# A change to a kernel

A Trainium2 kernel in raw Bass. Each change is traced through the code before it is run; then its result is given, and at the end why.

## The inputs

The reference program's inputs, by name, type and shape:

~~~text
x: float32 [128, 64, 128]
ctx_1024: float32 [128, 64, 128]
mask_1x1xSxS2_if1: int32 [1, 1, 64, 64]
mask_BxS2_if1: int32 [128, 64]
g_xattn: float32 [4]
g_ffn: float32 [4]
L0_xattn_Wq: float32 [128, 128]
L0_xattn_Wk: float32 [128, 128]
L0_xattn_Wv: float32 [128, 128]
L0_xattn_Wp: float32 [128, 128]
L0_xattn_bp: float32 [128]
L0_ffn_ln_gamma: float32 [128]
L0_ffn_ln_beta: float32 [128]
L0_ffn_router_w: float32 [8, 128]
L0_ffn_gate_up_w: float32 [8, 768, 128]
L0_ffn_down_w: float32 [8, 128, 384]
L0_ffn_shared_gate_up_w: float32 [256, 128]
L0_ffn_shared_down_w: float32 [128, 128]
L1_xattn_Wq: float32 [128, 128]
L1_xattn_bq: float32 [128]
L1_xattn_Wk: float32 [128, 128]
L1_xattn_bk: float32 [128]
L1_xattn_Wv: float32 [128, 128]
L1_xattn_bv: float32 [128]
L1_xattn_Wo: float32 [128, 128]
L1_xattn_bo: float32 [128]
L1_ffn_gate_w: float32 [8, 128]
L1_ffn_gate_b: float32 [8]
L1_ffn_rms_w: float32 [8]
L1_ffn_w1: float32 [8, 128, 256]
L1_ffn_b1: float32 [8, 256]
L1_ffn_w2: float32 [8, 256, 128]
L1_ffn_b2: float32 [8, 128]
L2_xattn_w_q: float32 [128, 128]
L2_xattn_w_k: float32 [128, 128]
L2_xattn_w_v: float32 [128, 128]
L2_xattn_w_o: float32 [128, 128]
L2_ffn_weight: float32 [128, 128]
L2_ffn_bias: float32 [128]
L3_xattn_Wq: float32 [16, 128, 8]
L3_xattn_bq: float32 [16, 8]
L3_xattn_Wk: float32 [16, 128, 8]
L3_xattn_bk: float32 [16, 8]
L3_xattn_Wv: float32 [16, 128, 8]
L3_xattn_bv: float32 [16, 8]
L3_xattn_Wo: float32 [128, 128]
L3_xattn_bo: float32 [128]
L3_ffn_router_w: float32 [8, 128]
L3_ffn_w1: float32 [8, 512, 128]
L3_ffn_b1: float32 [8, 512]
L3_ffn_w2: float32 [8, 128, 512]
L3_ffn_b2: float32 [8, 128]
~~~

## The kernel

This version passes the check below. Parts that the changes do not touch are left out, as marked.

~~~python
from contextlib import ExitStack
import numpy as np
import concourse.bass as bass
from concourse import mybir
F32 = mybir.dt.float32
F16 = mybir.dt.float16
BF16 = mybir.dt.bfloat16
F8 = mybir.dt.float8e4
I32 = mybir.dt.int32
ALU = mybir.AluOpType
ACT = mybir.ActivationFunctionType
AX = mybir.AxisListType.X
# ... lines 13 to 15 left out
TOK = BATCH * SEQ
TILES = TOK // P
LT = 4
CW = LT * P
CHUNKS = TILES // LT
NP = CHUNKS + 1
NK = CHUNKS + 2
NS = TILES + 2
NT = TILES + 1
# ... lines 25 to 30 left out
K0 = 4
# ... lines 32 to 38 left out
GT = 8
NG = TILES // GT
# ... lines 41 to 50 left out
def program(nc, a, out):
    xg = nc.dram_tensor("xg", (XROWS, XW), F32, kind="Internal").ap()
    yg = nc.dram_tensor("yg", (YROWS, D), F32, kind="Internal").ap()
    with ExitStack() as ctx:
# ... lines 55 to 62 left out
        x_sb = sb("x_sb", [P, (TILES + LT) * D])
# ... lines 64 to 98 left out
        rows = sb("rows", [1, 4, D])
# ... lines 100 to 133 left out
        tokc = sb("tokc", [P, TILES])
# ... lines 135 to 140 left out
        msel = sb("msel", [P, NG, 2, GT, E], BF16)
# ... lines 142 to 145 left out
        mpos = sb("mpos", [P, NG, 2, GT])
        posi = sb("posi", [P, NG, 2, GT], I32)
# ... lines 148 to 175 left out
        s_ps, s_max, s_sub, p_ok, t_ps, pt_ok, pv_ps, rd_ok, at_sb = map(
            sem, ("s_ps", "s_max", "s_sub", "p_ok", "t_ps", "pt_ok", "pv_ps", "rd_ok", "at_sb"))
# ... lines 178 to 200 left out
        CREDITED = [pt_ok, s_sub, t_ps, pv_ps, at_sb, y_ps, x_up, s_ps,
# ... lines 202 to 229 left out
        def _(sp):
# ... lines 231 to 234 left out
            x_tiles = x_sb[:, 0:TILES * D].rearrange("p (t d) -> p t d", d=D)
# ... lines 236 to 240 left out
            load(rows[:, :, :], a["rows"])
# ... lines 242 to 326 left out
            def experts(lay):
# ... lines 328 to 333 left out
                if lay == 0:
                    sp.wait_ge(m["sc_done"], 16 * 2 * TILES)
                else:
                    for k in range(4):
                        sp.wait_ge(m[f"sd{k}"], 16 * 2 * GT * (NG // 4))
# ... lines 339 to 371 left out
        def _(pool):
            e = pool
            for s in CREDITED:
                e.sem_inc(s, K0)
# ... lines 376 to 379 left out
            fill(x_sb[:, TILES * D:], 0.0)
# ... lines 381 to 406 left out
                e.tensor_tensor(dst, dst, cos, ALU.mult).then_inc(rope1, 1)
                rot = kv_rot[:, :].rearrange("p (a b) -> p a b", b=cos.shape[-1])
                e.tensor_tensor(rot, rot, sin, ALU.mult).then_inc(rope1, 1)
                e.wait_ge(rope1, val(i, u, 4, 2 * k + 2))
                e.tensor_tensor(dst, dst, rot, ALU.add).then_inc(done, 1)
            def rope_k(i, u):
                rope(i, u, 0, v3(kT[:, :], 8), cosk[:, :].rearrange("p (a b) -> p a b", a=1).broadcast_to([P, 8, SEQ]),
                     sink[:, :].rearrange("p (a b) -> p a b", a=1).broadcast_to([P, 8, SEQ]), kt_ok, 0)
            def rope_v(i, u):
                rot = v3(kv_rot[:, :], 8)
                e.wait_ge(q_ev, val(i, u, 5, 4))
                e.tensor_tensor(v3(v32[:, :], 8), v3(v32[:, :], 8),
                                cosv[:, :].rearrange("p (a b) -> p a b", a=1).broadcast_to([P, 8, SEQ]), ALU.mult).then_inc(rope1, 1)
                e.tensor_tensor(rot, rot, sinv[:, :].rearrange("p (a b) -> p a b", a=1).broadcast_to([P, 8, SEQ]), ALU.mult)\
                    .then_inc(rope1, 1)
                e.wait_ge(rope1, val(i, u, 4, 4))
                if i is not None or u >= 2:
                    e.wait_ge(pv_ps, val(i, u - 1, LT, K0))
                for par in range(2):
                    rows_ = slice(64 * par, 64 * par + 64)
                    m = e.tensor_tensor(v2[rows_, u % 2, :, :].rearrange("p t (x y) -> p (t x) y", y=32)[:, :, DH * par:DH * par + DH],
                                    v3(v32[rows_, :], 64), v3(kv_rot[rows_, :], 64), ALU.add)
                m.then_inc(v_ok, 1)
                e.wait_ge(v_ok, val(i, u, 1, 1))
            def x_bias(lay, i, u):
                if lay == 2:
                    return
                e.wait_ge(ln_xn, val(i, u, 1, ATT[lay] * NP + 1))
                e.tensor_tensor(v3(xs(i, u, 0, LT), LT), v3(xs(i, u, 0, LT), LT),
                                gbo[:, :].rearrange("p (a d) -> p a d", a=1).broadcast_to([P, LT, D]), ALU.add).then_inc(x_b, 1)
            def y_sum(i, u):
                m = MO[0]
                e.wait_ge(m[f"yi{u % 2}"], 16 * (u // 2 + 1) if i is None else i * 16 + 16 * (u // 2 + 1))
                e.tensor_tensor(yin[u % 2][:, :, 0, :], yin[u % 2][:, :, 0, :], yin[u % 2][:, :, 1, :], ALU.add)\
                    .then_inc(m["y2"], 1)
            def attention(lay):
                if lay == 0:
                    rope_k(None, 0)
                if lay == 1:
                    y_sum(None, 0)
                    y_sum(None, 1)
                ln(ATT[lay], None, 0)
                if lay == 0:
                    rope_v(None, 0)
                    rope_k(None, 1)
                ln(ATT[lay], None, 1)
                if lay != 2:
                    e.wait_ge(gb_ok, lay - lay // 3 + 1)
                def turn(i, u):
                    if lay == 0:
                        rope_v(i, u + 1)
                    if lay == 1 and u + 2 < CHUNKS:
                        y_sum(i, u + 2)
                    if i is not None or u + 2 <= CHUNKS:
                        ln(ATT[lay], i, u + 2)
                    x_bias(lay, i, u)
                    if lay == 0:
                        rope_k(i, u + 2)
                turn(None, 0)
                turn(None, 1)
                with e.Fori(0, (CHUNKS - 4) // 2) as i:
                    turn(i, 2)
                    turn(i, 3)
                turn(None, CHUNKS - 2)
                turn(None, CHUNKS - 1)
            def attention_routed(lay):
                m = MO[lay]
                def norm(c):
                    b = (c % 2) * LT
                    e.wait_ge(m["mv"], c + 1)
                    e.tensor_scalar(mrstd[:, 0, b:b + LT], mmv[:, b:b + LT, 1], EPS, None, ALU.add).then_inc(m["ve"], 1)
                    e.wait_ge(m["ve"], c + 1)
                    e.tensor_tensor(mrstd[:, 1, b:b + LT], mrstd[:, 0, b:b + LT],
                                    mhalf[:, 0:1].broadcast_to([P, LT]), ALU.pow).then_inc(m["rstd"], 1)
                def rows(c):
                    b = (c % 2) * LT
                    if c >= 8 and c % 2 == 0:
                        e.wait_ge(m[f"sd{c // 2 % 4}"], 16 * 2 * GT * (c // 8))
                    e.wait_ge(m["rstd"], c + 1)
                    for t in range(LT):
# ... lines 487 to 518 stand in the diff
                    e.wait_ge(zero_done, 16)
                def norm(g):
                    e.wait_ge(m["mv"], g + 1)
                    if g >= 2:
                        e.wait_ge(m["xn"], g - 1)
                    if lay == 0:
                        e.tensor_scalar(mrstd[:, g % 2, :], mmv[:, :, 1], 1.0 + EPS, EPS * EPS, ALU.mult, ALU.add)\
                            .then_inc(m["ve"], 1)
                    else:
                        e.tensor_scalar(mrstd[:, g % 2, :], mmv[:, :, 1], EPS, None, ALU.add).then_inc(m["ve"], 1)
                    e.wait_ge(m["ve"], g + 1)
                    e.tensor_tensor(mrstd[:, g % 2, :], mrstd[:, g % 2, :],
                                    mhalf[:, 0:1].broadcast_to([P, GT]), ALU.pow).then_inc(m["rstd"], 1)
                def scatter(g):
                    e.wait_ge(m["seq"], MSTEPS[lay] * (g + 1))
                    for c in range(2):
                        for t in range(GT):
                            e.indirect_dma_start(
                                out=xg, out_offset=bass.IndirectOffsetOnAxis(ap=posi[:, g, c, t:t + 1], axis=0),
                                in_=gio[:, g % 2, t, :], in_offset=None, bounds_check=XROWS - 1)\
                                .then_inc(m["sc_done"], 16)
                norm(0)
                for g in range(NG):
                    if g + 1 < NG:
                        norm(g + 1)
                    scatter(g)
            def route1(i, u):
                f = FF[1]
                e.wait_ge(f["r_seq"], val(i, u, RSTEPS[1], 3))
                e.tensor_tensor(rs[:, 1, :], rs[:, 0, :], eps1[:, :], ALU.add).then_inc(f["r_act"], 1)
                e.wait_ge(f["r_act"], val(i, u, 2, 1))
                e.tensor_tensor(rs[:, 2, :], rs[:, 1, :], mhalf[:, :], ALU.pow).then_inc(f["r_act"], 1)
            def feed_forward(lay):
                ln(FFP[lay], None, 0)
                if lay == 1:
                    route1(None, 0)
                with e.Fori(0, CHUNKS // 2) as i:
                    for u in range(2):
                        ln(FFP[lay], i, u + 1)
                        if lay == 1:
                            route1(i, u + 1)
            def results_out(lay):
                m = MO[lay]
                for j in range(NB):
                    e.wait_ge(m["y_ok"], j + 1)
                    b = j % WBUF
                    for t in range(2):
                        e.indirect_dma_start(out=yg, out_offset=bass.IndirectOffsetOnAxis(ap=yidx[:, b, t:t + 1], axis=0),
                                             in_=ysb[:, b, t, :], in_offset=None, bounds_check=YROWS - 1)\
                            .then_inc(m[f"ys{b}"], 16)
                for b in range(WBUF):
                    e.wait_ge(m[f"ys{b}"], 32 * (NB // WBUF))
            attention(0)
            barrier(e, 0)
            dispatch(0)
            barrier(e, 1)
            results_out(0)
            barrier(e, 2)
            attention(1)
            barrier(e, 3)
            feed_forward(1)
            barrier(e, 4)
            attention(2)
            barrier(e, 5)
            feed_forward(2)
            barrier(e, 6)
            attention_routed(3)
            barrier(e, 7)
            results_out(3)
            barrier(e, 8)
            for u in range(CHUNKS):
                y = yfin[u % 4]
                e.wait_ge(MO[3][f"yi{u % 4}"], 16 * (u // 4 + 1))
                e.tensor_tensor(y[:, :, 0, :], y[:, :, 0, :], y[:, :, 1, :], ALU.add).then_inc(MO[3]["y2"], 1)
        @block.scalar
        def _(act):
            e = act
            e.wait_ge(init, N_INIT)
            e.wait_ge(const_in, 16 * N_CONST)
            e.dma_start(xg[E * REGION:, :], a["pads"][E * SLOT:, :]).then_inc(zero_done, 16)
            e.activation(tg[:, :], tg[:, :], ACT.Tanh).then_inc(setup, 1)
            def xt(ph, i, u):
                n = val(i, u, 1, ph * NP + 1)
                e.wait_ge(xt_ps, n)
                if i is not None or u >= 2:
# ... lines 604 to 606 left out
                    else:
                        e.wait_ge(FF[1]["up_ps"], val(i, u - 1, sum(GROUPS[1]), K0))
# ... lines 609 to 614 left out
            def k_out(lay, i, u):
# ... lines 616 to 618 left out
                if i is not None or u >= 2:
                    e.wait_ge(s_ps, val(i, u - 1, LT, K0 + lay * NS))
# ... lines 621 to 626 left out
            def v_out(lay, i, u):
# ... lines 628 to 635 left out
                if i is not None or u >= 2:
                    e.wait_ge(pv_ps, val(i, u - 1, LT, K0 + lay * TILES))
# ... lines 638 to 642 left out
            def q_out(lay, i, u):
                if i is not None or u >= 2:
                    e.wait_ge(s_ps, val(i, u - 1, LT, K0 + lay * NS))
                kw = {} if lay in (0, 2) else {"bias": vec[:, (8 if lay == 1 else 9):(9 if lay == 1 else 10)]}
                q_use(lay, i, u, QUSES[lay] - 1, qT[:, u % 2, :], scale=ATTN_SCALE, **kw)
            def exps(lay, i, u, s):
                e.wait_ge(s_sub, val(i, u, LT, K0 + lay * NS + s + 1))
                e.activation(sc[:, s % 2], sc[:, s % 2], ACT.Exp).then_inc(p_ok, 1)
            def p_high(lay, i, u, s):
                e.wait_ge(t_ps, val(i, u, LT, K0 + lay * NT + s + 1))
                e.wait_ge(pv_ps, val(i, u, LT, K0 + lay * TILES + s - 1))
                e.activation(pT[:, s % 2, :], psT[:, :], ACT.Copy).then_inc(pt_ok, 1)
            def inverse(lay, i, u):
                e.wait_ge(pv_ps, val(i, u, LT, K0 + lay * TILES + LT))
                e.wait_ge(at_sb, val(i, u, 1, K0 + lay * CHUNKS))
# ... lines 658 to 761 left out
            def feed_forward(lay):
# ... lines 763 to 766 left out
                def block_act(i, u, hb):
                    n = u * nb + hb
                    e.wait_ge(f["up_ps"], val(i, u, nb, K0 + hb + 1))
                    e.wait_ge(f["dn_ps"], val(i, u, nb, K0 + hb - 3))
# ... lines 771 to 783 left out
            def dispatch(lay):
# ... lines 785 to 809 left out
                for g in range(NG):
# ... lines 811 to 892 left out
        def _(pe):
# ... lines 894 to 896 left out
            def ln_t(ph, i, u):
                n = val(i, u, 1, ph * NP + 1)
                e.wait_ge(ln_xn, n)
                if ph in ATT and (i is not None or u >= 4):
                    e.wait_ge(x_up, val(i, u - 4, 1, K0 + ATT.index(ph) * CHUNKS + 1))
# ... lines 902 to 929 left out
            def scores(lay, i, u, s):
# ... lines 931 to 934 left out
                e.wait_ge(s_sub, val(i, u, LT, K0 + lay * NS + s))
# ... lines 936 to 953 left out
            def p_turn(lay, i, u, s):
                e.wait_ge(p_ok, val(i, u, LT, lay * NS + s + 1))
                e.wait_ge(pt_ok, val(i, u, LT, lay * NT + s + K0))
# ... lines 957 to 959 left out
            def weigh(lay, i, u, s):
                b = u % 2
                if s == 0:
                    v_ready(e, lay, i, u)
                    e.wait_ge(at_sb, val(i, u, 1, lay * CHUNKS + K0))
                e.wait_ge(pt_ok, val(i, u, LT, lay * NT + s + 1 + K0))
# ... lines 966 to 977 left out
                m.then_inc(pv_ps, 1)
            def bias_row(lay):
# ... lines 980 to 984 left out
                e.matmul(psX[:, 0:D], ones[0:1, :], rows[0:1, lay, :], start=(lay == 0), stop=True).then_inc(gb_ps, 1)
                e.wait_ge(gb_ok, lay - lay // 3 + 1)
            def out_proj(lay, i, u):
                e.wait_ge(at_sb, val(i, u, 1, lay * CHUNKS + 1 + K0))
                if i is not None or u + 3 <= CHUNKS:
                    e.wait_ge(xt_sb, val(i, u + 3, 1, ATT[lay] * NP + 1))
                elif u >= 1:
                    e.wait_ge(x_up, val(i, u, 1, lay * CHUNKS + K0))
# ... lines 993 to 1030 left out
            def attention_routed(lay):
                m = MO[lay]
                def turn_x(i, u):
                    e.wait_ge(m["xn"], val(i, u, 1, -2))
                    e.wait_ge(x_up, val(i, min(u, CHUNKS + 1), 1, K0 + lay * CHUNKS - 1))
# ... lines 1036 to 1103 left out
                e.wait_ge(m["seq"], MSTEPS[lay] * (NG - 1) + 20)
# ... lines 1105 to 1114 left out
            def dispatch(lay):
# ... lines 1116 to 1159 left out
                for g in range(NG):
# ... lines 1161 to 1168 left out
                    if g + 1 < NG:
                        turn_x(g + 1, 0)
                        turn_x(g + 1, 1)
                e.wait_ge(m["seq"], MSTEPS[lay] * NG)
# ... lines 1173 to 1226 left out
            def feed_forward(lay):
                ph = FFP[lay]
                if lay == 2:
                    e.wait_ge(wq_ok, 8)
                    def quant_out(i, u):
                        e.wait_ge(q16_ok, val(i, u, 1, 1 + K0))
                        e.wait_ge(f16_ok, val(i, u, 1, K0))
# ... lines 1234 to 1244 left out
                def up(i, u, hb):
# ... lines 1246 to 1248 left out
                    e.wait_ge(f["act_ok"], val(i, u, nb, K0 + hb - 3))
                    e.matmul(psU[n % 4], w_ffn[:, hb * P:(hb + 1) * P], xT[:, u % 2, :], start=True, stop=True)\
                        .then_inc(f["up_ps"], 1)
                def down(i, u, hb):
                    n = u * nb + hb
                    y = psG[u % 2]
                    if hb == 0:
                        e.wait_ge(f["g_done"], val(i, u, 1, K0 - 1))
                    e.wait_ge(f["act_ok"], val(i, u, nb, K0 + hb + 1))
# ... lines 1258 to 1299 left out
        def _(dve):
# ... lines 1301 to 1346 left out
            def shift(lay, i, u, s):
                n = val(i, u, LT, lay * NS + s + 1)
                e.wait_ge(s_ps, val(i, u, LT, K0 + lay * NS + s + 1))
                e.wait_ge(t_ps, val(i, u, LT, K0 + lay * NT + s - 1))
# ... lines 1351 to 1354 left out
            def normalise(lay, i, u):
                e.wait_ge(rd_ok, val(i, u, 1, lay * CHUNKS + 1))
                e.wait_ge(y_ps, val(i, u, 1, K0 + lay * CHUNKS))
                e.tensor_tensor(aT[:, :], psO[:, :], rden[:, :], ALU.mult).then_inc(at_sb, 1)
            def x_update(lay, i, u):
                e.wait_ge(y_ps, val(i, u, 1, K0 + lay * CHUNKS + 1))
# ... lines 1361 to 1417 left out
            def attention_routed(lay):
# ... lines 1419 to 1427 left out
                def steps(g, first):
                    k = [MSTEPS[lay] * g + first]
# ... lines 1430 to 1516 left out
                for u in range(CHUNKS + 5):
# ... lines 1518 to 1521 left out
                    for s in range(LT):
# ... lines 1523 to 1545 left out
                        if s == 3:
# ... lines 1547 to 1550 left out
                            if u % 2 == 0 and 0 <= gn < NG:
# ... lines 1552 to 1562 left out
            def dispatch(lay):
# ... lines 1564 to 1670 left out
                for g in range(NG):
                    if g + 1 < NG:
# ... lines 1673 to 1680 left out
                    if g + 1 < NG:
# ... lines 1682 to 1721 left out
            def experts(lay):
# ... lines 1723 to 1732 left out
                def rows(j):
                    b = j % WBUF
                    flag, part = yflag[:, j % 2, 0, :], yflag[:, j % 2, 1, :]
                    e.wait_ge(m[f"xl{b}"], 16 * (j // WBUF + 1))
                    if j >= WBUF:
                        e.wait_ge(m[f"ys{b}"], 32 * (j // WBUF))
                    e.tensor_tensor(flag, xin[:, b, :, D], eb[:, 1, j:j + 1].broadcast_to([P, 2]), ALU.is_equal).then_inc(m["row"], 1)
                    e.wait_ge(m["row"], 4 * j + 1)
                    e.tensor_tensor(yidx[:, b, :], xin[:, b, :, D + 1], flag, ALU.subtract).then_inc(m["row"], 1)
                    e.tensor_tensor(part, xin[:, b, :, D + 2], flag, ALU.mult).then_inc(m["row"], 1)
                    e.wait_ge(m["row"], 4 * j + 3)
                    e.tensor_tensor(ygate[:, b, :], xin[:, b, :, D + 3], part, ALU.add).then_inc(m["row"], 1)
# ... lines 1745 to 1758 left out
                rows(0)
                for j in range(NB):
# ... lines 1761 to 1764 left out
                    if j + 1 < NB:
                        rows(j + 1)
                result(NB - 1)
            def gating(i, u, part):
                f, total = FF[1], RSTEPS[1]
                k = [{0: 0, 1: 3, 2: 7}[part]]
                first = [True]
                def step(fn, *args):
                    if not first[0]:
                        e.wait_ge(f["r_seq"], val(i, u, total, k[0]))
                    first[0] = False
# ... lines 1776 to 1798 left out
            def feed_forward(lay):
                ph = FFP[lay]
                if lay == 2:
                    def quantise(i, u):
                        if i is not None or u >= 2:
                            e.wait_ge(f_ps, val(i, u - 1, 1, K0))
# ... lines 1805 to 1812 left out
                    with e.Fori(0, CHUNKS // 2) as i:
                        for u in range(2):
                            ln_stats(i, u + 1)
                            e.wait_ge(f_ps, val(i, u, 1, 1 + K0))
                            e.tensor_copy(y16[:, :], psY[:, :]).then_inc(f16_ok, 1)
                            e.wait_ge(f16_ok, val(i, u, 1, 1 + K0))
                            e.tensor_tensor(acc[:, :, :], v3(y16[:, :], LT), bias2[:, :].rearrange("p (a b) -> p a b", a=1)
                                            .broadcast_to([P, LT, D]), ALU.add).then_inc(fb_ok, 1)
                            e.wait_ge(fb_ok, val(i, u, 1, 1 + K0))
# ... lines 1822 to 1827 left out
                def combine1(i, u):
# ... lines 1829 to 1834 left out
                    e.wait_ge(f["dn_ps"], val(i, u, nb, K0 + nb))
                    e.wait_ge(f["g_done"], val(i, u, 1, K0))
# ... lines 1837 to 1872 left out
def kernel(**inputs):
# ... lines 1874 to 1892 left out
    arrays = {
# ... lines 1894 to 1901 left out
        "mask_bk": np.concatenate([arr("mask_BxS2_if1").reshape(TILES, 2, SEQ),
                                   np.ones((2 * LT, 2, SEQ), arr("mask_BxS2_if1").dtype)]).transpose(1, 0, 2)[None],
        "rows": np.stack([arr("L0_xattn_bp"), arr("L1_xattn_bo"), np.zeros(D, f32), arr("L3_xattn_bo")])[None],
# ... lines 1905 to 1907 left out
        "tokc": 2 * np.arange(TOK, dtype=f32).reshape(TILES, P).T + 1,
# ... lines 1909 to 1953 left out
~~~

## The check

Each version is built for the chip and then run in the instruction-level simulator with its race detector on. The run must end, and the outputs must be finite and agree with the reference within bounds. A version can fail by a data race, a semaphore race, a deadlock, NaN or inf, wrong values, a read of memory that it has not written, or a refusal by the build. The simulator fills memory that was never written with NaN and refuses most reads of bytes that still belong to an earlier tile.

## Change 1, to the kernel above

~~~diff
--- before.py
+++ after.py
@@ -487,32 +487,45 @@
                         mm = e.tensor_scalar(ring[c // 2 % 4][:, b + t, 0:D], xs(None, c, t), mmv[:, b + t, 0:1],
                                              mrstd[:, 1, b + t:b + t + 1], ALU.subtract, ALU.mult)
                     mm.then_inc(m["nrm"], 1)
-                def scatter(g, c):
-                    if c == 0:
+                def scatter(k):
+                    g, c, t0 = k // 8, k // 4 % 2, 2 * (k % 4)
+                    if k % 8 == 0:
                         e.wait_ge(m["seq"], MSTEPS[lay] * (g + 1))
                         e.wait_ge(m["nrm"], 2 * g + 2)
-                    for t in range(GT):
+                    for t in range(t0, t0 + 2):
                         e.indirect_dma_start(
                             out=xg, out_offset=bass.IndirectOffsetOnAxis(ap=posi[:, g, c, t:t + 1], axis=0),
                             in_=ring[g % 4][:, t, :], in_offset=None, bounds_check=XROWS - 1)\
                             .then_inc(m[f"sd{g % 4}"], 16)
+                def behind_weighing(u, s):
+                    k = 4 * (u - 6) + s - 3
+                    if k >= 0:
+                        e.wait_ge(pv_ps, K0 + lay * TILES + u * LT + s + 1)
+                        scatter(k)
                 ln(ATT[lay], None, 0)
                 ln(ATT[lay], None, 1)
                 e.wait_ge(gb_ok, lay - lay // 3 + 1)
-                for u in range(CHUNKS + 5):
+                for u in range(CHUNKS):
+                    behind_weighing(u, 0)
                     if u + 2 <= CHUNKS:
                         ln(ATT[lay], None, u + 2)
-                    if 2 <= u < CHUNKS + 2:
+                    if u >= 2:
                         norm(u - 2)
-                    if u < CHUNKS:
-                        x_bias(lay, None, u)
-                    if 2 <= u < CHUNKS + 2:
+                    x_bias(lay, None, u)
+                    behind_weighing(u, 1)
+                    if u >= 2:
                         rows(u - 2)
-                    if u >= 6 and u % 2 == 0:
-                        scatter((u - 6) // 2, 0)
-                    if u >= 7 and u % 2 == 1:
-                        scatter((u - 7) // 2, 1)
-                scatter(NG - 1, 1)
+                    behind_weighing(u, 2)
+                    behind_weighing(u, 3)
+                first = 4 * (CHUNKS - 6)
+                norm(CHUNKS - 2)
+                rows(CHUNKS - 2)
+                for k in range(first, 8 * (NG - 3)):
+                    scatter(k)
+                norm(CHUNKS - 1)
+                rows(CHUNKS - 1)
+                for k in range(8 * (NG - 3), 8 * NG):
+                    scatter(k)
             def dispatch(lay):
                 m = MO[lay]
                 if lay == 0:
~~~

### Trace

1. Hunk inventory, in order.
 - `scatter(g, c)` becomes `scatter(k)`. Each call issues two indirect DMAs for `g = k // 8`, `c = k // 4 % 2`, tiles `t0, t0+1`. It touches `posi`, `ring[g % 4]`, `xg` and `sd{g % 4}`; its waits on `seq` and `nrm` apply at `k % 8 == 0`.
 - New `behind_weighing(u, s)`: `k = 4 * (u - 6) + s - 3`, a Pool wait on `pv_ps`, then `scatter(k)`.
 - The main loop goes from `range(CHUNKS + 5)` to `range(CHUNKS)`. Calls of `behind_weighing` are interleaved with `ln`, `norm`, `x_bias` and `rows`.
 - The tail is `norm`/`rows` of CHUNKS-2, scatters `first .. 8*(NG-3)-1`, `norm`/`rows` of CHUNKS-1, then scatters `8*(NG-3) .. 8*NG-1`.

2. Decoding of `scatter(k)`. For k = 0..3, g = 0, c = 0 and t0 = 0, 2, 4, 6. For k = 4..7, c = 1 with the same t0. Eight calls of two DMAs give 16 DMAs per group, equal to the old 2 × GT = 16. Each adds 16, so a group adds 256 to its `sd`. The constant in `rows`, `16 * 2 * GT * (c // 8)`, is 256 per use, which agrees. Full coverage therefore needs every k from 0 to 8·NG-1 exactly once.

3. Operands. `posi[:, g, c, t:t + 1]` and `ring[g % 4][:, t, :]` are the same forms as in the removed loop, issued from the same Pool queue, so no new operand kind appears.

4. Are the `seq` and `nrm` waits early enough in the order? For k = 8g the call is at s = 3, u = 6 + 2g. `rows(u - 2)` = `rows(2g + 4)` has run by then in Pool program order, so `nrm >= 2g + 2` is within what Pool has issued. The old `scatter((u - 6) // 2, 0)` stood at the end of the same turn. Calls with k % 8 != 0 follow that wait on the same queue, whose sequencer took the wait first. This closes.

5. Can the ring slot be overwritten too early, or can `rows` wait for a scatter not yet issued? `rows(8)` runs at u = 10 and waits `sd0 >= 256`, which needs k = 0..7. `behind_weighing(10, 1)` has just issued k = 14. In general, at even u the wait needs k up to 4u-33, while k up to 4u-26 has been issued. In the tail, `rows(CHUNKS - 2)` needs group NG-5, whose last k is 8·NG-33. Since CHUNKS = 2·NG, the loop has passed that index. The full multiple of 256 also needs every increment of the slot's earlier uses, as the Trainium skill's DMA page requires the full count for completion. The line `e.wait_ge(m[f"sd{c // 2 % 4}"], 16 * 2 * GT * (c // 8))` closes it.

6. Coverage of k by the loop. At u = 6, s = 0, 1, 2 give k = -3, -2, -1, which are skipped; s = 3 gives 0. At u = 7, k = 1, 2, 3, 4. At u = 8, k = 5..8. A middle turn u gives 4(u-6)-3 to 4(u-6), without gaps. The last turn, u = CHUNKS-1, gives 4·CHUNKS-31 to 4·CHUNKS-28. The loop therefore covers 0 .. 4·CHUNKS-28.

7. Coverage by the tail. `first = 4 * (CHUNKS - 6)` = 4·CHUNKS-24. From `CHUNKS = TILES // LT` with LT = 4 and `NG = TILES // GT` with GT = 8, 4·CHUNKS = 8·NG. Hence 8·(NG-3) = 4·CHUNKS-24 and `range(first, 8 * (NG - 3))` is empty. The second range covers 8·NG-24 .. 8·NG-1. The values 4·CHUNKS-27, -26 and -25 are issued by no line.

8. Check with an illustrative size, CHUNKS = 8, NG = 4. The loop gives k = 0..4, `first` = 8, the first tail range is 8..7 and the second is 8..31. k = 5, 6, 7 are missing. With CHUNKS = 16 and NG = 8, the loop ends at 36 and the tail starts at 40, so 37, 38 and 39 are missing. The gap does not depend on size.

9. What the gap costs. 8·NG-27 = 8·(NG-4)+5, so the missing calls are group NG-4, c = 1, tiles 2 to 7. That is six DMAs and 96 increments absent from `sd{(NG-4) % 4}`. That slot's next user would be group NG, which does not exist, so no later `rows` wait meets the shortfall inside this function.

10. Who waits on the total? In the SP `experts`, for lay != 0: `for k in range(4): sp.wait_ge(m[f"sd{k}"], 16 * 2 * GT * (NG // 4))`. Each slot must reach 256·(NG/4), exactly the full count of its NG/4 groups. The slot of group NG-4 stops at 256·(NG/4) - 96. The only printed increments are those of `scatter`, and the passing code needed that exact number. The SP wait is never met, and the expert input loads behind it are never issued. DVE `rows(j)` then waits on `xl{b}`, and Pool `results_out(3)` waits on `y_ok`.

11. Does the new Pool wait also close a cycle? At u = 7, s = 0 Pool waits for the weighing of tile (7, 0) before `ln(ATT[lay], None, 9)`. PE `out_proj(6)` waits for `xt_sb` of chunk 9, which descends from that `ln`. If PE issues `out_proj(6)` before `weigh` of (7, 0), the kernel stops there. The PE turn order in the routed attention is left out, so this stays open. Its failure would also be a deadlock.

12. Other uses of `pv_ps`. The wait `K0 + lay * TILES + u * LT + s + 1` matches the one-increment-per-tile scheme of `m.then_inc(pv_ps, 1)`. The last value asked is K0 + lay·TILES + TILES, which the final tile reaches. There is no overshoot.

13. Weighing. The missing scatters would also leave `xg` rows unwritten, but SP's wait stands before the expert loads, so those rows are not reached. Step 11 could only stop the run earlier, in the same way. The certain fault on every schedule is the short `sd` count: the version is forecast to hang with SP waiting in `experts(3)`.

Verdict before the run: it deadlocks (chance of passing: 2 in 100).

### Result

The version deadlocked.

~~~text
DeadlockException: Deadlock detected!
simulate(): machine quiescent with 19 timeline(s) still parked — deadlock:
  core 0 I-20109: parked on SemWait { wait: SyncWait { sync_type: semaphore, id: 225, ant_name: Some("m_xl0_3"), wait_mode: sem_ge_imm, wait_value: Some(16), wait_reg: None }, receive_overhead_ns: 29 }
  core 0 I-2042: parked on SemWait { wait: SyncWait { sync_type: semaphore, id: 234, ant_name: Some("m_sd0_3"), wait_mode: sem_ge_imm, wait_value: Some(512), wait_reg: None }, receive_overhead_ns: 0 }
  core 0 I-26859: parked on SemWait { wait: SyncWait { sync_type: semaphore, id: 225, ant_name: Some("m_xl0_3"), wait_mode: sem_ge_imm, wait_value: Some(16), wait_reg: None }, receive_overhead_ns: 7 }
[cut]
~~~

## Trying a fix

Steps 7 to 10 found it. The message's `m_sd0_3` wait for 512 is SP's in `experts`: 256 * (NG // 4) gives NG = 8, CHUNKS = 16. Calls 37 to 39 are missing from group 4, slot 0, leaving 416. The `m_xl0_3` waits for 16 follow. `first` must be 37.

~~~diff
--- before.py
+++ after.py
@@ -518,5 +518,5 @@
                     behind_weighing(u, 2)
                     behind_weighing(u, 3)
-                first = 4 * (CHUNKS - 6)
+                first = 4 * (CHUNKS - 6) - 3
                 norm(CHUNKS - 2)
                 rows(CHUNKS - 2)
~~~

The loop ends at k = 36 and the tail now issues 37 to 39, then 40 to 63, so every call occurs once and all four `sd` counts reach 512. Group 4's `seq` and `nrm` waits stand at k = 32, earlier on Pool. Reaching the `sd0` wait suggests that step 11's cycle did not close. The remaining risk is a race or wrong value in the expert phase, hidden by the stop. Chance of passing: 92 in 100.

The patched version passed the check.

The run confirms that the calls missing between loop and tail were the fault; it was not run on a chip. The patch cures it and gives up no part of the change. "`first` must be 37" is too strict: `range(first - 3, 8 * (NG - 3))` would issue the same calls. Giving the 512 wait to SP rests on the printed `experts` line; the message names no engine. The 512 alone allows NG from 8 to 11; the short slot being `sd0`, the slot of group NG-4, makes it 8. What reaching the `sd0` wait says about step 11 rests on SP lines that are left out. Passing does not prove each hunk alone.

## Why change 1 failed

The rule is that a wait for an exact total needs every increment that makes it up: `experts` asks for `16 * 2 * GT * (NG // 4)` on each `sd`, so each `k` must be issued once. Before the change, `scatter(g, c)` looped over `range(GT)` whole, once for each g and c. A chip would hang too (not run): the Trainium skill's page on debugging hangs lists unsatisfiable semaphore waits as a cause.

The trace in hindsight. The forecast was right. Steps 6 and 7 decided it, and steps 9 and 10 put the shortfall on the slot and the wait that the message shows.

Step 4 places k = 8g at u = 6 + 2g for every g, which holds only up to g = NG-4. The last three groups are issued in the tail, after `rows(CHUNKS - 1)`, so its conclusion about `nrm` stands.

Step 11 rested on the left-out PE turn order. The passing run settles it: the patched version keeps the same `pv_ps` waits in `behind_weighing` and ends, so they close no cycle. Step 8's second size, 16 and 8, fits the message.

To carry over. When one loop of DMAs is split between an interleaved part with an offset index and a tail, compute the last index of the first and the first index of the second, and compare the number issued per semaphore with the exact total that the consumer waits for.
